# A change to a kernel

A Trainium2 kernel in raw Bass. Each change is traced through the code before it is run; then its result is given, and at the end why.

## The inputs

From the reference program:

~~~python
kernel_name = 'mk_xattn_ffn_d1_seqx_r4_fd9c96'
~~~

The reference program's inputs, by name, type and shape:

~~~text
x: float32 [4, 512, 512]
ctx_2048: float32 [4, 512, 512]
mask_BxSx4224_bf0: bool [4, 512, 1056]
L0_xattn_wq: float32 [512, 512]
L0_xattn_wk: float32 [512, 512]
L0_xattn_wv: float32 [512, 512]
L0_xattn_wo: float32 [512, 512]
L0_ffn_gate_w: float32 [64, 512]
L0_ffn_gate_up_proj: float32 [64, 512, 384]
L0_ffn_down_proj: float32 [64, 192, 512]
L0_ffn_shared_gate_w: float32 [384, 512]
L0_ffn_shared_up_w: float32 [384, 512]
L0_ffn_shared_down_w: float32 [512, 384]
~~~

## The kernel

This version passes the check below. Parts that the changes do not touch are left out, as marked.

~~~python
from contextlib import ExitStack
import numpy as np
import concourse.bass as bass
from concourse import mybir
F32 = mybir.dt.float32
F32R = mybir.dt.float32r
BF16 = mybir.dt.bfloat16
I32 = mybir.dt.int32
U32 = mybir.dt.uint32
ALU = mybir.AluOpType
ACT = mybir.ActivationFunctionType
AX = mybir.AxisListType
P = 128
B, S, D = 4, 512, 512
T = B * S
C = D // P
NT = S // P
KV = 2 * S
E, K, CAP = 64, 6, 128
I = 192
SI = 2 * I
EPS = 1e-5
SCALE = float(D) ** -0.5
ROWS = T + CAP
OVER = float(1 << 20)
BANKS = 4
FIRST = [("xnT", i) for i in range(NT)] + [("q", m) for m in range(C)] + [("k", m) for m in range(C)] + [("v", 0)]
def groups_of(more):
    nxt = more * 1
    return (
        [("pT", n) for n in range(6)] + [("v", 1), ("pT", 6), ("pT", 7), ("v", 2), ("v", 3)]
        + [("av", 0), ("av", 1)] + [("xnT", 0), ("xnT", 1)] * nxt + [("av", 2), ("av", 3)]
        + [("xnT", 2), ("xnT", 3)] * nxt + [("wo", i) for i in range(NT)]
        + [("q", 0), ("q", 1)] * nxt + [("x2T", i) for i in range(NT)] + [("q", 2), ("q", 3)] * nxt
        + ([("logitsT", 0), ("k", 0), ("logits", 0), ("k", 1), ("k", 2), ("k", 3), ("v", 0), ("pos", 0), ("pos", 1)]
           if more else [("logits", 0), ("logits", 1), ("pos", 0), ("tab", 0), ("tabw", 0)])
    )
GROUPS = {"first": FIRST, True: groups_of(True), False: groups_of(False)}
PER = len(GROUPS[True])
assert PER % BANKS == 0
AT = {key: {name: n for n, name in enumerate(groups)} for key, groups in GROUPS.items()}
SPLIT = {key: [g for g in groups if g[0] in ("xnT", "q", "k", "v", "pT", "av", "x2T")]
         for key, groups in GROUPS.items()}
SPLIT_AT = {key: {name: n for n, name in enumerate(groups)} for key, groups in SPLIT.items()}
FIRST_ITEMS = ["wq'", "wk'", "gate", "ctxT'", "wv'"]
ITEMS = ["ctx", "wo", "ctxT'", "wq'", "wk'", "wv'"]
LAST_ITEMS = ["ctx", "wo", "sg", "su", "sd"]
POINTS = 4 + 3 + 2 * C
AT_ONCE = 4
WSLOT = {"wq'": 0, "wk'": 1, "wv'": 0, "wo": 1}
def place(b, key, group):
    return AT[key][group] if key == "first" else len(FIRST) + b * PER + AT[key][group]
def split_place(b, key, group):
    if key == "first":
        return SPLIT_AT[key][group]
    return len(SPLIT["first"]) + b * len(SPLIT[True]) + SPLIT_AT[key][group]
def item_index(key, name):
    if key == "first":
        return FIRST_ITEMS.index(name)
    return len(FIRST_ITEMS) + (ITEMS if key else LAST_ITEMS).index(name)
def item_place(b, key, name):
    return item_index(key, name) + (0 if key == "first" else b * len(ITEMS))
def attention_and_router(nc, ctx, sem, t, table, x2_rows, second_sum, x2T_kept, kept):
    def sb(name, shape, dt=F32):
        return ctx.enter_context(nc.sbuf_tensor(name, shape, dt))
    def pair(name, shape):
        return sb(name + "_hi", shape, F32R), sb(name + "_lo", shape, F32R)
# ... lines 68 to 92 left out
    before = sb("before", [P, P], BF16)
# ... lines 94 to 117 left out
    earlier = sb("earlier", [P, NT + 1, E], BF16)
# ... lines 119 to 122 left out
    def plain(h):
        return h.bitcast(F32)
    def three(operand):
        return tuple(h[:, 0:3, :] for h in operand)
# ... lines 127 to 137 left out
    bank = ctx.enter_context(nc.psum_tensor("bank", [P, BANKS, 512], F32))
    scores = ctx.enter_context(nc.psum_tensor("scores", [P, 2, KV], F32))
# ... lines 140 to 193 left out
    def flat(operand):
        return tuple(h[:, :, :].rearrange("p c n -> p (c n)") for h in operand)
    def weight(name):
        return tuple(h[:, WSLOT[name], :].rearrange("p (c n) -> p c n", n=D) for h in w)
    def item_dest(name):
        if name in WSLOT:
            return tuple(h[:, WSLOT[name], :] for h in w)
        if name == "gate":
            return gate[:, :, 0, :], gate[:, :, 1, :]
        if name in ("sg", "su"):
            return kept.sg if name == "sg" else kept.su
        if name == "sd":
            return tuple(h.rearrange("p c n -> p (c n)") for h in kept.sd)
        return flat({"ctxT'": ctxT, "ctx": cx}[name])
    def item_stage(key, name):
        to = stage[:, item_index(key, name) % 2, :]
        if name == "gate":
            return to[:, 0:C * E].rearrange("p (c e) -> p c e", e=E)
        return to[:, 0:3 * D] if name in ("sg", "su", "sd") else to
    def split_dest(group):
        kind, n = group
        if kind in ("xnT", "x2T"):
            return tuple(h[:, :, n * P:(n + 1) * P] for h in (xnT if kind == "xnT" else x2T))
        if kind == "pT":
            i, c = n // 2, (n % 2) * 4
            return tuple(h[:, c:c + 4, i * P:(i + 1) * P] for h in pT)
        to = {"q": qT, "k": kT, "v": v, "av": qT}[kind]
        return tuple(h[:, n:n + 1, :] for h in to)
    def bank_of(key, group):
        return bank[:, (AT[key][group] + (0 if key == "first" else len(FIRST))) % BANKS, :]
    def split_source(key, group):
        inner = P if group[0] in ("xnT", "x2T", "pT") else 512
        return bank_of(key, group).rearrange("p (c n) -> p c n", n=inner)
# ... lines 227 to 293 left out
        def link(ins):
            steps[0] += 1
            ins.then_inc(pool_step, 1)
            pool.wait_ge(pool_step, steps[0])
# ... lines 298 to 321 left out
        def first_norm(n):
            pool.wait_ge(var_ready, n + 1)
            pool.tensor_tensor(rstd[:, :], veps[:, :], half[:, :], ALU.pow).then_inc(rstd_ready, 1)
# ... lines 325 to 356 left out
        def high_item(b, key, name):
            n = item_index(key, name)
            loads = n // 2 + 1 if key == "first" else b * (len(ITEMS) // 2) + n // 2 + 1
            act.wait_ge(stage_loaded[n % 2], loads * 16)
            act.activation(item_dest(name)[0], item_stage(key, name), ACT.Copy).then_inc(item_high, 1)
        def after(b, key, group):
            act.wait_ge(group_full, place(b, key, group) + 1)
        def high(b, key, group):
            after(b, key, group)
            act.activation(split_dest(group)[0], split_source(key, group), ACT.Copy).then_inc(high_done, 1)
        def exp(b, i):
            act.wait_ge(negmax_ready, b * NT + i + 1)
            act.activation(pbuf[:, i % 2, :], scores[:, i % 2, :], ACT.Exp,
                           bias=negmax[:, i:i + 1], scale=SCALE,
                           accum_out=rowsum[:, i:i + 1]).then_inc(exp_done, 1)
        def body(b, more):
            def h(*groups):
                for group in groups:
                    high(b, more, group)
# ... lines 376 to 442 left out
        def first_high(c):
            act.wait_ge(stage_loaded[0] if c == C - 1 else wq_loaded[c], 16)
            part = slice(c * D, (c + 1) * D)
            return act.activation(item_dest("wq'")[0][:, part], item_stage("first", "wq'")[:, part], ACT.Copy)
# ... lines 447 to 469 left out
    def vector(dve, two):
        step = [0]
        def link(ins):
            step[0] += 1
            ins.then_inc(vec_step, 1)
            dve.wait_ge(vec_step, step[0])
        def low_item(b, key, name):
            dve.wait_ge(item_high, item_place(b, key, name) + 1)
            hi, lo = item_dest(name)
            dve.tensor_tensor(lo, item_stage(key, name), hi.bitcast(F32),
                              ALU.subtract).then_inc(item_low, 1)
        def low(b, key, group):
            dve.wait_ge(high_done, split_place(b, key, group) + 1)
            hi, lo = split_dest(group)
            dve.tensor_tensor(lo, split_source(key, group), hi.bitcast(F32),
                              ALU.subtract).then_inc(group_taken, 1)
        def layernorm_stats(by_tile=False):
            for i in range(NT):
                if by_tile:
                    dve.wait_ge(x_tile_loaded[i], 16)
                last = dve.bn_stats(stats[:, i, :], xn[:, i, :])
            link(last)
            for i in range(NT):
                last = dve.bn_aggr(mv[:, i, :], stats[:, i, :])
            link(last)
            dve.tensor_scalar(veps[:, :], mv[:, :, 1], EPS, None, ALU.add).then_inc(var_ready, 1)
        def layernorm_apply():
            for i in range(NT):
                dve.tensor_scalar(xn[:, i, :], xn[:, i, :], mv[:, i, 0:1], rstd[:, i:i + 1],
                                  ALU.subtract, ALU.mult).then_inc(xn_ready, 1)
        def maximum(b, i):
            dve.wait_ge(scores_full, b * NT + i + 1)
            link(dve.reduce_max(mx[:, i:i + 1], scores[:, i % 2, :], AX.X))
            dve.tensor_scalar(negmax[:, i:i + 1], mx[:, i:i + 1], -SCALE, None,
                              ALU.mult).then_inc(negmax_ready, 1)
        def last_routes(b, after):
# ... lines 506 to 561 left out
            link(dve.tensor_tensor(tmp[:, 1, :], added, kept.tab[:, :, 0], ALU.add))
            link(dve.tensor_tensor(kept.idx_all[:, 0:E], tmp[:, 1, :], tmp[:, 0, :], ALU.subtract))
            dve.nop().then_inc(group_taken, 1)
            dve.nop().then_inc(kept.idx_ready, 1)
# ... lines 566 to 576 left out
            for n in range(2):
                dve.wait_ge(hot_w_high, n + 1)
                of_n = slice(n * 2 * K, (n + 1) * 2 * K)
                dve.tensor_tensor(hot_w[:, of_n, 1, :], hot[:, of_n, :],
                                  hot_w[:, of_n, 0, :].bitcast(F32), ALU.subtract).then_inc(hot_w_ready, 1)
            two.dve_prologue(dve)
            after(("tabw", 0))
# ... lines 584 to 588 left out
        def body(b, more):
            def after(group):
                dve.wait_ge(group_full, place(b, more, group) + 1)
            def l(*groups):
                for group in groups:
                    low(b, more, group)
            def second_norm(i):
                dve.wait_ge(rstd_ready, b * (NT + 1) + 1 + (1 if more else 0) + i + 1)
                dve.tensor_scalar(x2[:, i, :], res[:, i, :], mv2[:, i, 0:1], rstd2[:, i:i + 1],
                                  ALU.subtract, ALU.mult).then_inc(x2_ready, 1)
            l(("pT", 0), ("pT", 1))
            maximum(b, 2)
# ... lines 601 to 743 left out
    def tensor(pe, two):
        def cols(n, width=P):
            return slice(n * width, (n + 1) * width)
        ALL = slice(None)
        def project(b, key, *groups, pace=False):
            for group in groups:
                kind, m = group
                wt = weight("w" + kind + "'")
                claim(b, key, group)
                if kind == "v":
                    terms = [(at(xnT, ALL, c, cols(m)), at(wt, ALL, c, ALL)) for c in range(C)]
                else:
                    terms = [(at(wt, ALL, c, cols(m)), at(xnT, ALL, c, ALL)) for c in range(C)]
                chain(key, group, terms, pace)
        def at(operand, *index):
            return tuple(h[index] for h in operand)
        def claim(b, key, group):
            pe.wait_ge(group_taken, place(b, key, group) + 1)
        def taken(b, key, group):
            pe.wait_ge(group_taken, place(b, key, group) + 1 + BANKS)
        def item(b, key, name):
            pe.wait_ge(item_low, item_place(b, key, name) + 1 + 2)
        def chain(key, group, terms, pace):
            for n, (still, moving) in enumerate(terms):
                last = product(pe, bank_of(key, group), still, moving, n == 0, n == len(terms) - 1)
                if pace and n == len(terms) - 2:
                    last.then_inc(paced, 1)
            last.then_inc(group_full, 1)
        def transposes(b, key, group, source):
            claim(b, key, group)
            for j in range(4):
                last = pe.transpose(bank_of(key, group)[:, cols(j)], source[:, cols(j)], ident[:, :])
            last.then_inc(group_full, 1)
        def scores_of(b, i, new_keys=None):
            if i >= 2:
                pe.wait_ge(exp_done, b * NT + i - 1)
            for half_, keys in ((0, ctxT), (1, kT)):
                if half_ and new_keys:
                    new_keys()
                for c in range(C):
                    last = product(pe, scores[:, i % 2, cols(half_, S)], at(qT, ALL, c, cols(i)),
                                   at(keys, ALL, c, ALL), c == 0, c == C - 1)
                    if i >= 2 and c == C - 2:
                        last.then_inc(paced, 1)
            last.then_inc(scores_full, 1)
# ... lines 789 to 817 left out
                for k in range(K):
                    a = i * K + k
                    last = pe.matmul(bank_of(False, ("tab", 0))[:, 0:E], at_slot[:, a, :],
                                     hot_tok[:, a, :], start=a == 0, stop=a == NT * K - 1)
            last.then_inc(group_full, 1)
            two.pe_gate(pe, 3)
            two.pe_up(pe, 3)
            two.pe_prologue(pe)
            claim(b, False, ("tabw", 0))
            for a in range(NT * K):
                if a % (2 * K) == 0:
                    pe.wait_ge(hot_w_ready, a // (2 * K) + 1)
                last = pe.matmul(bank_of(False, ("tabw", 0))[:, 0:2 * E], at_slot[:, a, :],
                                 hot_w[:, a, :, :].rearrange("p h e -> p (h e)"),
                                 start=a == 0, stop=a == NT * K - 1)
            last.then_inc(group_full, 1)
        def body(b, more):
            def pT_of(i):
                pe.wait_ge(exp_done, b * NT + i + 1)
                for n in (2 * i, 2 * i + 1):
                    transposes(b, more, ("pT", n), pbuf[:, i % 2, cols(n % 2, 512)])
            def next_xnT(*tiles):
                for i in tiles:
                    pe.wait_ge(xn_ready, (b + 1) * NT + i + 1)
                    transposes(b, more, ("xnT", i), xn[:, i, :])
            pT_of(0)
            scores_of(b, 2)
            pT_of(1)
            scores_of(b, 3)
            pT_of(2)
            project(b, more, ("v", 1), pace=True)
            pT_of(3)
            project(b, more, ("v", 2), ("v", 3), pace=True)
            item(b, more, "ctx")
            taken(b, more, ("pT", 2 * NT - 1))
            for m in range(C):
                claim(b, more, ("av", m))
                for c in range(2 * C):
                    if m == 0 and c == C:
                        taken(b, more, ("v", C - 1))
                    last = product(pe, bank_of(more, ("av", m)), at(cx if c < C else v, ALL, c % C, cols(m)),
                                   at(pT, ALL, c, ALL), c == 0, c == 2 * C - 1)
                    if c % C == C - 2:
                        last.then_inc(paced, 1)
                last.then_inc(group_full, 1)
                if more and m == 1:
                    next_xnT(0, 1)
            if more:
                next_xnT(2, 3)
            item(b, more, "wo")
            wo = weight("wo")
            for i in range(NT):
                claim(b, more, ("wo", i))
                for c in range(C):
                    if i == 0:
                        taken(b, more, ("av", c))
                    last = product(pe, bank_of(more, ("wo", i)), at(qT, ALL, c, cols(i)),
                                   at(wo, ALL, c, ALL), c == 0, c == C - 1)
                last.then_inc(group_full, 1)
            if more:
                taken(b, more, ("xnT", NT - 1))
                item(b, more, "wq'")
                project(b, more, ("q", 0), ("q", 1))
            if not more:
                item(b, more, "sd")
                two.pe_gate(pe, 0)
            for i in range(NT):
                pe.wait_ge(x2_ready, b * NT + i + 1)
                transposes(b, more, ("x2T", i), x2[:, i, :])
            if not more:
                last_routes(b)
                return
            if more:
                project(b, more, ("q", 2), ("q", 3))
            taken(b, more, ("x2T", NT - 1))
            claim(b, more, ("logitsT", 0))
            for c in range(C):
                last = product(pe, bank_of(more, ("logitsT", 0))[0:E, :], (gate[:, c, 0, :], gate[:, c, 1, :]),
                               at(x2T, ALL, c, ALL), c == 0, c == C - 1)
            last.then_inc(group_full, 1)
            if more:
                item(b, more, "wk'")
                project(b, more, ("k", 0))
            pe.wait_ge(logitsT_ready, b + 1)
            transposes(b, more, ("logits", 0), xn[:, 0, :])
            if more:
                project(b, more, ("k", 1), ("k", 2), ("k", 3))
                item(b, more, "wv'")
                project(b, more, ("v", 0))
                taken(b, more, ("q", 3))
                scores_of(b + 1, 0, lambda: taken(b, more, ("k", 3)))
            for i in range(NT):
                if i % 2 == 0:
                    pe.wait_ge(chosen_ready, b + 1)
                    claim(b, more, ("pos", i // 2))
                pos = bank_of(more, ("pos", i // 2))[:, cols(i % 2, E)]
                pe.matmul(pos, before[:, :], chosen_b[:, i, :], start=True, stop=False)
                last = pe.matmul(pos, ones[:, :], earlier[:, i, :], start=False, stop=True)
                if i % 2:
                    last.then_inc(group_full, 1)
            if more:
                scores_of(b + 1, 1)
        pe.wait_ge(const_ready, 2)
        for n in range(24):
            pe.transpose(scores[:, 0, cols(n % 4)], ident[:, :], ident[:, :])
        for i in range(NT):
            pe.wait_ge(xn_ready, i + 1)
            transposes(0, "first", ("xnT", i), xn[:, i, :])
        wq = weight("wq'")
        pe.wait_ge(high_done, NT)
        pe.wait_ge(item_high, 1)
        for turn, (still, moving) in enumerate(((wq[0], xnT[0]), (wq[0], xnT[1]), (wq[1], xnT[0]))):
            if turn == 1:
                taken(0, "first", ("xnT", NT - 1))
            if turn == 2:
                item(0, "first", "wq'")
            for m in range(C):
                if turn == 0:
                    claim(0, "first", ("q", m))
                for c in range(C):
                    last = pe.matmul(bank_of("first", ("q", m)), still[:, c, cols(m)], moving[:, c, :],
                                     start=turn == 0 and c == 0, stop=turn == 2 and c == C - 1)
                if turn == 2:
                    last.then_inc(group_full, 1)
        item(0, "first", "wk'")
        project(0, "first", *[("k", m) for m in range(C)])
        item(0, "first", "wv'")
        project(0, "first", ("v", 0))
        taken(0, "first", ("q", C - 1))
        item(0, "first", "ctxT'")
        scores_of(0, 0, lambda: taken(0, "first", ("k", C - 1)))
        scores_of(0, 1)
        for b in range(B - 1):
            body(b, True)
        body(B - 1, False)
    return Programs(sync, gpsimd, scalar, vector, tensor)
def product(pe, out, still, moving, first, last):
    pe.matmul(out, still[0], moving[0], start=first, stop=False)
    pe.matmul(out, still[0], moving[1], start=False, stop=False)
    return pe.matmul(out, still[1], moving[0], start=False, stop=last)
GU = C * 2 * I
HP = 2 * P
ROW = GU + D
RAW = 4
GU_SLOTS = 2
DN_SLOTS = 3
EO = 4
PAIRS = [(b, m) for b in (0, B - 1, *range(1, B - 1)) for m in range(3)]
LEAD_PAIRS = 4
LEAD_TILES = 2
TILES_OF = {b: [(b, i) for i in range(NT)] for b in range(B)}
def shared_events(batches):
    order, tiles = [], list(TILES_OF[0][LEAD_TILES:])
    for b in batches:
        halves = [(side, n) for n, pair in enumerate(PAIRS) if pair[0] == b and n >= LEAD_PAIRS
                  for side in ("gate", "up")]
        while tiles:
            order += [halves.pop(0), ("down", tiles.pop(0))]
        order += halves
        tiles = list(TILES_OF[b])
    return order + [("down", tile) for tile in tiles]
LAST = B - 2
STAGE_EVENTS = shared_events((B - 1, *range(1, LAST)))
TAIL_EVENTS = [(side, n) for n, pair in enumerate(PAIRS) if pair[0] == LAST for side in ("gate", "up")] + \
    [("down", tile) for tile in TILES_OF[LAST]]
EVENTS = STAGE_EVENTS + TAIL_EVENTS
EVENT_AT, BEGUN_AT = {}, {}
for _k, _event in enumerate(STAGE_EVENTS):
    EVENT_AT[3 * _k + (_event[0] != "down")] = _event
    if _event[0] != "down":
        BEGUN_AT[3 * _k] = _event
assert max(EVENT_AT) < E - 4
for _k, _event in enumerate(TAIL_EVENTS[:2]):
    BEGUN_AT[E - 4 + 2 * _k], EVENT_AT[E - 3 + 2 * _k] = _event, _event
for _k, _event in enumerate(TAIL_EVENTS[2:]):
    EVENT_AT[E + _k] = _event
STEPS = max(EVENT_AT) + 2
SPLITS = {}
_at = 0
for _n in range(LEAD_PAIRS - 1, len(PAIRS)):
    _before = PAIRS[(_n // 3 - 1) * 3][0]
    _at = max(_at + 1, EVENTS.index(("down", TILES_OF[_before][-1])))
    if ("up", _n) in EVENTS:
        _at = max(_at, EVENTS.index(("up", _n)))
    SPLITS[EVENTS[_at]] = _n
EVENT_STEP = {event: step for step, event in EVENT_AT.items()}
SETS = [("shared", tile) for tile in TILES_OF[0][:LEAD_TILES]]
for _e in range(E):
    SETS.append(("expert", _e))
    if _e in EVENT_AT and EVENT_AT[_e][0] == "down":
        SETS.append(("shared", EVENT_AT[_e][1]))
CHAINED = len(SETS)
SETS += [("shared", tile) for tile in TILES_OF[LAST]]
SET_NO = {what: r for r, what in enumerate(SETS)}
assert len(SETS) == E + T // P and len(SETS) % 2 == 0
PIECES = [("gu", 0, 0), ("gu", 0, 1), ("gu", 1, 0), ("gu", 1, 1), ("dn", 0, 0), ("gu", 2, 0), ("gu", 2, 1),
          ("dn", 1, 0), ("dn", 2, 0)]
LEAD = len(PIECES)
for _e in range(3, E):
    PIECES += [("gu", _e, 0), ("gu", _e, 1), ("dn", _e, 0)]
PIECE_NO = {piece: n for n, piece in enumerate(PIECES)}
def experts(nc, ctx, sem, t, table, x2_rows, second_sum, x2T_kept, kept):
    def sb(name, shape, dt=F32):
        return ctx.enter_context(nc.sbuf_tensor(name, shape, dt))
    KB = 256
    HALF = GU // 2
    def halves(t):
        return t[:, 0:HALF], t[:, HALF:GU]
    raw = [sb(f"raw{n}", [P, ROW]) for n in range(2)]
    rest = [sb(f"rest{n}", [P, D]) for n in range(2)]
    gu = [(halves(sb("gu_hi0", [P, GU], F32R)), halves(sb("gu_lo0", [P, GU], F32R)))]
    raw.append(sb("raw2", [P, ROW]))
    sb("above_raw2", [P, D])
    gu_hi1 = sb("gu_hi1", [P, GU], F32R)
    sb("above_gu_hi1", [P, D])
    ssilu, shid, products = [], [], []
    for to, name in ((ssilu, "ssilu"), (shid, "shid")):
        for n in range(2):
            sb(f"above_{name}{n}", [P, 3 * D])
            to.append(sb(f"{name}{n}", [P, D])[:, :])
    raw.append(sb("raw3", [P, ROW]))
    sb("above_raw3", [P, D])
    dn_lo2 = sb("dn_lo2", [P, D], F32R)
    gu_lo1 = [sb("gu_lo1_0", [P, HALF], F32R)[:, :]]
    silu = [sb("silu0", [P, KB])]
    dn = [(sb(f"dn_hi{n}", [P, 2 * D], F32R), sb(f"dn_lo{n}", [P, D], F32R)) for n in range(2)]
    gu_lo1.append(sb("gu_lo1_1", [P, HALF], F32R)[:, :])
    silu.append(sb("silu1", [P, KB]))
    gu.append((halves(gu_hi1), gu_lo1))
    for n, above in enumerate((3, 3, 15, 7)):
        sb(f"above_product{n}", [P, above * D])
        products.append(sb(f"product{n}", [P, D])[:, :])
    kept.products = products
    xg = sb("xg", [P, 3, D])
    hid = sb("hid", [P, 2, HP])
    hidT = sb("hidT_hi", [P, 2, HP], F32R), sb("hidT_lo", [P, 2, HP], F32R)
    eo_more = sb("eo", [P, 2, D])
    eo = products[2:4] + [eo_more[:, n, :] for n in range(2)]
    xgT = sb("xgT_hi", [P, 2, D], F32R), sb("xgT_lo", [P, 2, D], F32R)
    dn.append((sb("dn_hi2", [P, 2 * D], F32R), dn_lo2))
    ident, tab, idx_all = kept.ident, kept.tab, kept.idx_all
    ps_hidT = ctx.enter_context(nc.psum_tensor("ps_hidT", [P, 512], F32))
    ps_xgT = ctx.enter_context(nc.psum_tensor("ps_xgT", [P, 512], F32))
    ps_dn = ctx.enter_context(nc.psum_tensor("ps_dn", [P, 2, 512], F32))
    ps_gu = ctx.enter_context(nc.psum_tensor("ps_gu", [P, 2, 512], F32))
    ps_sh = ctx.enter_context(nc.psum_tensor("ps_sh", [P, 2, 512], F32))
    raw_loaded = [sem(f"raw_loaded{n}") for n in range(RAW)]
    rest_loaded = [sem(f"rest_loaded{n}") for n in range(2)]
    gathered = [sem(f"gathered{n}") for n in range(3)]
    weights_high = sem("weights_high")
    weights_split = sem("weights_split")
    xgT_full = sem("xgT_full")
    xgT_high = sem("xgT_high")
    xgT_low = sem("xgT_low")
    gu_full = sem("gu_full")
    silu_ready = sem("silu_ready")
    hid_made = sem("hid_made")
    hidT_full = sem("hidT_full")
    hidT_high = sem("hidT_high")
    hidT_low = sem("hidT_low")
    sgate_full = sem("sgate_full")
    sup_full = sem("sup_full")
    ssilu_ready = sem("ssilu_ready")
    shid_made = sem("shid_made")
    shidT_high = sem("shidT_high")
    shidT_low = sem("shidT_low")
    dn_full = sem("dn_full")
    eo_ready = sem("eo_ready")
    added = [sem("added0"), sem("added1")]
    last_summed = sem("last_summed")
    summed = sem("summed")
    def gate_up_of(n, part):
        return raw[n % RAW][:, part * HALF:(part + 1) * HALF]
    def rest_rows(n):
        return (slice(0, I - P), slice(I - P, P))[::1 if n % 2 == 0 else -1]
    def cols(n, width=P):
        return slice(n * width, (n + 1) * width)
    def pair_banks(n):
        return ps_gu if n in (0, 2, len(PAIRS) - 2) else ps_sh
    def banks_before(n):
        return max(0, n - 1) if n < LEAD_PAIRS or n == len(PAIRS) - 1 else n
    def load_weights(sp, n):
        if n >= RAW:
            sp.wait_ge(weights_split, PIECE_NO["dn", n - RAW, 0] + 1)
        sp.dma_start(raw[n % RAW][:, :], t["expert"][n]).then_inc(raw_loaded[n % RAW], 16)
        if n % 2 == 0:
            if n >= 4:
                sp.wait_ge(weights_split, PIECE_NO["dn", n - 3, 0] + 1)
            sp.dma_start(rest[n // 2 % 2][:, :], t["rest"][n // 2]).then_inc(rest_loaded[n // 2 % 2], 16)
    def load_x2T(sp, b):
        for h in range(2):
            to = kept.x2T[b][h].rearrange("p c n -> p (c n)") if b >= 2 else \
                kept.x2T[b][h][:, :, :].rearrange("p c n -> p (c n)")
            sp.dma_start(to.bitcast(F32), x2T_kept[b, h]).then_inc(kept.x2T_loaded[b // 2], 16)
    def before_last_rows(sp):
        sp.wait_ge(kept.slots_free, B)
        sp.dma_start(tab[:, :, :].rearrange("p e b -> p (e b)"),
                     table.rearrange("(s e) b -> s (e b)", s=CAP)).then_inc(kept.tab_loaded, 16)
        sp.wait_ge(kept.group_full, kept.attended)
        load_x2T(sp, 0)
        sp.wait_ge(kept.item_low, kept.shared_split)
        load_weights(sp, 0)
        load_weights(sp, 1)
    def sync(sp):
        sp.wait_ge(kept.group_full, kept.projected)
        load_weights(sp, 2)
        sp.wait_ge(sup_full, 3)
        load_x2T(sp, 1)
        sp.wait_ge(kept.routed, 1)
        for n in range(3, 7):
            load_weights(sp, n)
        for e in range(E):
            if e == E - 12:
                sp.wait_ge(sup_full, 6)
                load_x2T(sp, 2)
            if e + 7 < E:
                load_weights(sp, e + 7)
    def gpsimd(pool):
        def index(what):
            kind, n = what
            n = n if kind == "expert" else E + n[0] * NT + n[1]
            return bass.IndirectOffsetOnAxis(ap=idx_all[:, n:n + 1], axis=0)
        def gather(e):
            if e >= E:
                return
            if e >= 3:
                pool.wait_ge(xgT_full, e - 2)
            pool.indirect_dma_start(out=xg[:, e % 3, :], out_offset=None, in_=x2_rows,
                                    in_offset=index(("expert", e))).then_inc(gathered[e % 3], 16)
        def add_rows(what):
            r = SET_NO[what]
            if r >= 2:
                pool.wait_ge(added[r % 2], r // 2 * 16)
            pool.wait_ge(eo_ready, r + 1)
            pool.indirect_dma_start(out=(t["out"], second_sum)[r % 2], out_offset=index(what),
                                    in_=eo[r % EO], in_offset=None,
                                    compute_op=ALU.add).then_inc(added[r % 2], 16)
        pool.wait_ge(kept.x2_stored, 16 * NT * B)
        pool.wait_ge(kept.base_stored, 16 * NT * (B + 1))
        pool.wait_ge(kept.idx_ready, 1)
        for e in range(3):
            gather(e)
        pool.wait_ge(kept.sum_cleared, 32)
        gather(3)
        add_rows(("shared", (0, 0)))
        gather(4)
        gather(5)
        add_rows(("shared", (0, 1)))
        gather(6)
        for e in range(E):
            gather(e + 7)
            add_rows(("expert", e))
            if e in EVENT_AT and EVENT_AT[e][0] == "down":
                add_rows(("shared", EVENT_AT[e][1]))
        def merge(first, past):
            return pool.dma_start(t["out"][first * S:past * S, :], second_sum[first * S:past * S, :],
                                  accum_op=ALU.add, max_dma_last_dim=4 * 2048)
        for n in range(2):
            pool.wait_ge(added[n], CHAINED // 2 * 16)
        merge(LAST, LAST + 1).then_inc(last_summed, 16)
        merge(0, LAST).then_inc(summed, 16)
        merge(LAST + 1, B).then_inc(summed, 16)
        pool.wait_ge(last_summed, 16)
        for tile in TILES_OF[LAST]:
            r = SET_NO["shared", tile]
            pool.wait_ge(eo_ready, r + 1)
            pool.indirect_dma_start(out=t["out"], out_offset=index(("shared", tile)), in_=eo[r % EO],
                                    in_offset=None, compute_op=ALU.add).then_inc(summed, 16)
        pool.wait_ge(summed, 32 + 16 * NT)
    def act_weights(act, first, past):
        for kind, n, part in PIECES[first:past]:
            act.wait_ge(raw_loaded[n % RAW], n // RAW * 16 + 16)
            if kind == "gu":
                act.activation(gu[n % GU_SLOTS][0][part], gate_up_of(n, part), ACT.Copy).then_inc(weights_high, 1)
            else:
                hi, (own_rows, _) = dn[n % DN_SLOTS][0], rest_rows(n)
                act.activation(hi[:, 0:D], raw[n % RAW][:, GU:ROW], ACT.Copy)
                act.wait_ge(rest_loaded[n // 2 % 2], n // 4 * 16 + 16)
                act.activation(hi[own_rows, D:2 * D], rest[n // 2 % 2][own_rows, :], ACT.Copy).then_inc(weights_high, 1)
    def act_silu(act, n):
        act.wait_ge(sgate_full, n + 1)
        if n >= 2:
            act.wait_ge(shid_made, n - 1)
        act.activation(ssilu[n % 2], pair_banks(n)[:, 0, :], ACT.Silu).then_inc(ssilu_ready, 1)
    def act_high(act, n):
        act.wait_ge(shid_made, n + 1)
        act.activation(kept.shidT[0][:, n % 3, :], shid[n % 2], ACT.Copy).then_inc(shidT_high, 1)
    def scalar(act):
        def high_xgT(e):
            act.wait_ge(xgT_full, e + 1)
            act.activation(xgT[0][:, e % 2, :], ps_xgT[:, :], ACT.Copy).then_inc(xgT_high, 1)
        def high_hidT(e):
            act.wait_ge(hidT_full, e + 1)
            act.activation(hidT[0][:, e % 2, :], ps_hidT[:, 0:HP], ACT.Copy).then_inc(hidT_high, 1)
        def gate(e):
            act.wait_ge(gu_full, e + 1)
            act.activation(silu[e % 2][:, 0:I], ps_gu[:, e % 2, 0:I], ACT.Silu).then_inc(silu_ready, 1)
        def out_rows(what):
            r = SET_NO[what]
            act.wait_ge(dn_full, r + 1)
            if r >= EO:
                act.wait_ge(added[r % 2], (r // 2 - 1) * 16)
            scale = tab[:, what[1], 1:2] if what[0] == "expert" else 1.0
            act.activation(eo[r % EO], ps_dn[:, r % 2, :], ACT.Copy, scale=scale).then_inc(eo_ready, 1)
        act_silu(act, 3)
        high_xgT(0)
        out_rows(("shared", (0, 0)))
        gate(0)
        high_xgT(1)
        act.wait_ge(kept.routed, 1)
        act_weights(act, 4, 5)
        high_xgT(2)
        out_rows(("shared", (0, 1)))
        act_weights(act, 5, 7)
        gate(1)
        high_xgT(3)
        high_hidT(0)
        act_weights(act, 7, LEAD)
        def step(e):
            kind, n = EVENT_AT[e - 1] if e - 1 in EVENT_AT else (None, None)
            if kind == "down":
                out_rows(("shared", n))
            elif kind == "gate":
                act_silu(act, n)
            if e + 1 < E:
                high_hidT(e + 1)
            if e < E:
                out_rows(("expert", e))
            if e + 3 < E:
                act_weights(act, PIECE_NO["gu", e + 3, 0], PIECE_NO["gu", e + 3, 0] + 1)
            if e + 2 < E:
                gate(e + 2)
            if e + 3 < E:
                act_weights(act, PIECE_NO["gu", e + 3, 1], PIECE_NO["gu", e + 3, 1] + 1)
            if e + 4 < E:
                high_xgT(e + 4)
            if (kind, n) in SPLITS:
                act_high(act, SPLITS[kind, n])
            if e + 3 < E:
                act_weights(act, PIECE_NO["dn", e + 3, 0], PIECE_NO["dn", e + 3, 0] + 1)
        for e in range(STEPS):
            step(e)
    def subtract(dve, lo, x, hi):
        return dve.tensor_tensor(lo, x, hi.bitcast(F32), ALU.subtract)
    def dve_weights(dve, first, past):
        for kind, n, part in PIECES[first:past]:
            dve.wait_ge(weights_high, PIECE_NO[kind, n, part] + 1)
            if kind == "gu":
                hi, lo = gu[n % GU_SLOTS]
                subtract(dve, lo[part], gate_up_of(n, part), hi[part]).then_inc(weights_split, 1)
            else:
                (hi, lo), (own_rows, other_rows) = dn[n % DN_SLOTS], rest_rows(n)
                subtract(dve, lo[:, :], raw[n % RAW][:, GU:ROW], hi[:, 0:D])
                subtract(dve, hi[other_rows, D:2 * D], rest[n // 2 % 2][own_rows, :],
                         hi[own_rows, D:2 * D]).then_inc(weights_split, 1)
    def dve_hid(dve, n):
        dve.wait_ge(ssilu_ready, n + 1)
        dve.wait_ge(sup_full, n + 1)
        if n >= 2:
            dve.wait_ge(shidT_high, n - 1)
        dve.tensor_tensor(shid[n % 2], ssilu[n % 2], pair_banks(n)[:, 1, :],
                          ALU.mult).then_inc(shid_made, 1)
    def dve_low(dve, n):
        dve.wait_ge(shidT_high, n + 1)
        subtract(dve, kept.shidT[1][:, n % 3, :], shid[n % 2],
                 kept.shidT[0][:, n % 3, :]).then_inc(shidT_low, 1)
    def low_xgT(dve, e):
        dve.wait_ge(xgT_high, e + 1)
        subtract(dve, xgT[1][:, e % 2, :], ps_xgT[:, :], xgT[0][:, e % 2, :]).then_inc(xgT_low, 1)
    def up(dve, e):
        dve.wait_ge(silu_ready, e + 1)
        dve.tensor_tensor(hid[:, e % 2, 0:I], silu[e % 2][:, 0:I], ps_gu[:, e % 2, I:2 * I], ALU.mult)
        dve.tensor_tensor(hid[:, e % 2, I:HP], silu[e % 2][:, P:I], ps_gu[:, e % 2, I + P:2 * I],
                          ALU.mult).then_inc(hid_made, 1)
    def dve_prologue(dve):
        low_xgT(dve, 0)
        dve_hid(dve, 3)
        dve_weights(dve, 2, 4)
        up(dve, 0)
        low_xgT(dve, 1)
    def vector(dve):
        def low_hidT(e):
            dve.wait_ge(hidT_high, e + 1)
            subtract(dve, hidT[1][:, e % 2, :], ps_hidT[:, 0:HP], hidT[0][:, e % 2, :]).then_inc(hidT_low, 1)
        dve_weights(dve, 4, 5)
        low_xgT(dve, 2)
        dve_weights(dve, 5, 7)
        up(dve, 1)
        low_xgT(dve, 3)
        low_hidT(0)
        dve_weights(dve, 7, LEAD)
        def step(e):
            kind, n = EVENT_AT[e - 1] if e - 1 in EVENT_AT else (None, None)
            if kind == "up":
                dve_hid(dve, n)
            if e + 1 < E:
                low_hidT(e + 1)
            if e + 3 < E:
                dve_weights(dve, PIECE_NO["gu", e + 3, 0], PIECE_NO["gu", e + 3, 0] + 1)
            if e + 2 < E:
                up(dve, e + 2)
            if e + 3 < E:
                dve_weights(dve, PIECE_NO["gu", e + 3, 1], PIECE_NO["gu", e + 3, 1] + 1)
            if e + 4 < E:
                low_xgT(dve, e + 4)
            if (kind, n) in SPLITS:
                dve_low(dve, SPLITS[kind, n])
            if e + 3 < E:
                dve_weights(dve, PIECE_NO["dn", e + 3, 0], PIECE_NO["dn", e + 3, 0] + 1)
        for e in range(STEPS):
            step(e)
    def pe_half(pe, n, side, full, chunks=(0, C)):
        b, m = PAIRS[n]
        x = kept.x2T[b]
        out = pair_banks(n)[:, side, :]
        if side == 0 and chunks[0] == 0:
            if b != B - 1 and m == 0:
                pe.wait_ge(kept.x2T_loaded[b // 2], 64 if b == 1 else 32)
            if n == len(PAIRS) - 2:
                pe.wait_ge(hid_made, E)
            elif banks_before(n):
                pe.wait_ge(shid_made, banks_before(n))
        w = (kept.sg, kept.su)[side]
        for c in range(*chunks):
            last = product(pe, out, [h[:, c * SI + m * P:c * SI + (m + 1) * P] for h in w],
                           [h[:, c, :] for h in x], c == 0, c == C - 1)
        if chunks[1] == C:
            last.then_inc(full, 1)
    def pe_gate(pe, n, chunks=(0, C)):
        pe_half(pe, n, 0, sgate_full, chunks)
    def pe_up(pe, n, chunks=(0, C)):
        pe_half(pe, n, 1, sup_full, chunks)
    def shared_down(pe, tile):
        b, i = tile
        r = SET_NO["shared", tile]
        if i == 0:
            pe.wait_ge(shidT_low, max(n for n, pair in enumerate(PAIRS) if pair[0] == b) + 1)
        if r >= 2:
            pe.wait_ge(eo_ready, r - 1)
        for m in range(3):
            last = product(pe, ps_dn[:, r % 2, :], [h[:, m, cols(i)] for h in kept.shidT],
                           [h[:, m, :] for h in kept.sd], m == 0, m == 2)
        last.then_inc(dn_full, 1)
    def rows(pe, e):
        pe.wait_ge(gathered[e % 3], e // 3 * 16 + 16)
        if e:
            pe.wait_ge(xgT_low, e)
        for c in range(C):
            last = pe.transpose(ps_xgT[:, cols(c)], xg[:, e % 3, cols(c)], ident[:, :])
        last.then_inc(xgT_full, 1)
    def gate_up(pe, e):
        pe.wait_ge(xgT_low, e + 1)
        if e < 2:
            pe.wait_ge(shid_made, 3)
        else:
            pe.wait_ge(hid_made, e - 1)
        w = gu[e % GU_SLOTS]
        for c in range(C):
            if c % 2 == 0:
                pe.wait_ge(weights_split, PIECE_NO["gu", e, c // 2] + 1)
            last = product(pe, ps_gu[:, e % 2, 0:2 * I], [h[:, e % 2, cols(c)] for h in xgT],
                           [h[c // 2][:, cols(c % 2, 2 * I)] for h in w], c == 0, c == C - 1)
        last.then_inc(gu_full, 1)
    def pe_prologue(pe):
        rows(pe, 0)
        shared_down(pe, (0, 0))
        gate_up(pe, 0)
        rows(pe, 1)
    def tensor(pe):
        def transpose_hidden(e):
            pe.wait_ge(hid_made, e + 1)
            if e:
                pe.wait_ge(hidT_low, e)
            for c in range(2):
                last = pe.transpose(ps_hidT[:, cols(c)], hid[:, e % 2, cols(c)], ident[:, :])
            last.then_inc(hidT_full, 1)
        def down(e):
            r = SET_NO["expert", e]
            pe.wait_ge(hidT_low, e + 1)
            pe.wait_ge(weights_split, PIECE_NO["dn", e, 0] + 1)
            pe.wait_ge(eo_ready, r - 1)
            out = ps_dn[:, r % 2, :]
            (h_hi, h_lo), (w_hi, w_lo) = [h[:, e % 2, :] for h in hidT], dn[e % DN_SLOTS]
            product(pe, out, (h_hi[:, 0:P], h_lo[:, 0:P]), (w_hi[:, 0:D], w_lo[:, :]), True, False)
            pe.matmul(out, h_hi[:, P:HP], w_hi[:, D:2 * D], start=False, stop=False)
            pe.matmul(out, h_lo[:, P:HP], w_hi[:, D:2 * D], start=False, stop=True).then_inc(dn_full, 1)
        rows(pe, 2)
        shared_down(pe, (0, 1))
        gate_up(pe, 1)
        rows(pe, 3)
        pe.wait_ge(kept.routed, 1)
        transpose_hidden(0)
        def step(e):
            if e < E:
                down(e)
            if e + 1 < E:
                transpose_hidden(e + 1)
            if e + 2 < E:
                gate_up(pe, e + 2)
            if e + 4 < E:
                rows(pe, e + 4)
            (kind, n), chunks = (None, None), (0, C // 2)
            if e in BEGUN_AT:
                kind, n = BEGUN_AT[e]
            elif e in EVENT_AT:
                (kind, n), chunks = EVENT_AT[e], (C // 2 if e < E else 0, C)
            if kind == "gate":
                pe_gate(pe, n, chunks)
            elif kind == "up":
                pe_up(pe, n, chunks)
            elif kind == "down":
                shared_down(pe, n)
        for e in range(STEPS):
            step(e)
    two = Programs(sync, gpsimd, scalar, vector, tensor)
    two.before_last_rows = before_last_rows
    two.act_weights, two.act_silu, two.act_high = act_weights, act_silu, act_high
    two.dve_weights, two.dve_hid, two.dve_low, two.dve_prologue = dve_weights, dve_hid, dve_low, dve_prologue
    two.pe_gate, two.pe_up, two.pe_prologue = pe_gate, pe_up, pe_prologue
    return two
class Programs:
    def __init__(self, sync, gpsimd, scalar, vector, tensor):
        self.sync, self.gpsimd, self.scalar, self.vector, self.tensor = sync, gpsimd, scalar, vector, tensor
class Kept:
    pass
def build(nc, t):
    table = nc.dram_tensor("table", (E * CAP, 2), F32, kind="Internal").ap()
    x2_rows = nc.dram_tensor("x2_rows", (ROWS, D), F32, kind="Internal").ap()
    second_sum = nc.dram_tensor("second_sum", (ROWS, D), F32, kind="Internal").ap()
    x2T_kept = nc.dram_tensor("x2T_kept", (B - 1, 2, P, C * S), F32, kind="Internal").ap()
    with ExitStack() as ctx:
        def sem(name):
            return ctx.enter_context(nc.semaphore(name))
        kept = Kept()
        kept.ident = ctx.enter_context(nc.sbuf_tensor("ident", [P, P], F32))
        kept.own = ctx.enter_context(nc.sbuf_tensor("own", [P, T // P], F32))
        kept.slot = ctx.enter_context(nc.sbuf_tensor("slot", [P, NT, K], I32))
        kept.rows = ctx.enter_context(nc.sbuf_tensor("rows", [P, NT, K, 2], F32))
        kept.tab = ctx.enter_context(nc.sbuf_tensor("tab", [P, E, 2], F32))
        kept.idx_all = ctx.enter_context(nc.sbuf_tensor("idx_all", [P, E + T // P], I32))
        kept.tab_loaded = sem("tab_loaded")
        with ExitStack() as memory:
            one = attention_and_router(nc, memory, sem, t, table, x2_rows, second_sum, x2T_kept, kept)
        with ExitStack() as memory:
            two = experts(nc, memory, sem, t, table, x2_rows, second_sum, x2T_kept, kept)
            block = memory.enter_context(nc.Block())
            @block.sync
            def _(sp):
                one.sync(sp, two.before_last_rows)
                two.sync(sp)
            @block.gpsimd
            def _(pool):
                one.gpsimd(pool)
                two.gpsimd(pool)
            @block.scalar
            def _(act):
                one.scalar(act, two)
                two.scalar(act)
            @block.vector
            def _(dve):
                one.vector(dve, two)
                two.vector(dve)
            @block.tensor
            def _(pe):
                one.tensor(pe, two)
                two.tensor(pe)
def kernel(x, ctx_2048, mask_BxSx4224_bf0, L0_xattn_wq, L0_xattn_wk, L0_xattn_wv, L0_xattn_wo,
           L0_ffn_gate_w, L0_ffn_gate_up_proj, L0_ffn_down_proj, L0_ffn_shared_gate_w,
           L0_ffn_shared_up_w, L0_ffn_shared_down_w):
    import concourse.bacc as bacc
    from concourse.bass_utils import run_bass_kernel_spmd
    def chunked(w):
        n = w.shape[1]
        return np.ascontiguousarray(w.reshape(-1, P, n).transpose(1, 0, 2).reshape(P, -1))
    def arr(a):
        return np.asarray(a)
    context = arr(ctx_2048)
    gate_up = arr(L0_ffn_gate_up_proj).reshape(E, C, P, 2 * I).transpose(0, 2, 1, 3).reshape(E, P, C * 2 * I)
    down = arr(L0_ffn_down_proj)
    arrays = {
        "x": np.ascontiguousarray(arr(x).reshape(T, D)),
        "ctx": np.ascontiguousarray(context.reshape(T, D)),
        "ctxT": np.stack([chunked(context[b].T) for b in range(B)]),
        "wqT": chunked(arr(L0_xattn_wq).T),
        "wkT": chunked(arr(L0_xattn_wk).T),
        "wvT": chunked(arr(L0_xattn_wv).T),
        "woT": chunked(arr(L0_xattn_wo).T),
        "gateT": chunked(arr(L0_ffn_gate_w).T),
        "shared_gate": chunked(arr(L0_ffn_shared_gate_w).T),
        "shared_up": chunked(arr(L0_ffn_shared_up_w).T),
        "shared_down": chunked(arr(L0_ffn_shared_down_w).T),
        "expert": np.concatenate([gate_up, down[:, 0:P]], axis=2),
        "rest": np.ascontiguousarray(down[:, P:I]).reshape(E // 2, P, D),
    }
    nc = bacc.Bacc("TRN2", target_bir_lowering=False, num_devices=1)
    t = {name: nc.dram_tensor(name + "_in", a.shape, mybir.dt.from_np(a.dtype), kind="ExternalInput").ap()
         for name, a in arrays.items()}
    t["out"] = nc.dram_tensor("out_rows", (ROWS, D), F32, kind="ExternalOutput").ap()
    build(nc, t)
    r = run_bass_kernel_spmd(nc, [{name + "_in": a for name, a in arrays.items()}], core_ids=[0])
    return r.results[0]["out_rows"][0:T].reshape(B, S, D)
~~~

## The check

Each version is built for the chip and then run in the instruction-level simulator with its race detector on. The run must end, and the outputs must be finite and agree with the reference within bounds. A version can fail by a data race, a semaphore race, a deadlock, NaN or inf, wrong values, a read of memory that it has not written, or a refusal by the build. The simulator fills memory that was never written with NaN and refuses most reads of bytes that still belong to an earlier tile.

## Change 1, to the kernel above

~~~diff
--- before.py
+++ after.py
@@ -1013,6 +1013,7 @@
 PIECES = [("gu", 0, 0), ("gu", 0, 1), ("gu", 1, 0), ("gu", 1, 1), ("dn", 0, 0), ("gu", 2, 0), ("gu", 2, 1),
           ("dn", 1, 0), ("dn", 2, 0)]
 LEAD = len(PIECES)
+POOL_RESTS = 3
 for _e in range(3, E):
     PIECES += [("gu", _e, 0), ("gu", _e, 1), ("dn", _e, 0)]
 PIECE_NO = {piece: n for n, piece in enumerate(PIECES)}
@@ -1066,6 +1067,7 @@
     gathered = [sem(f"gathered{n}") for n in range(3)]
     weights_high = sem("weights_high")
     weights_split = sem("weights_split")
+    rest_split = sem("rest_split")
     xgT_full = sem("xgT_full")
     xgT_high = sem("xgT_high")
     xgT_low = sem("xgT_low")
@@ -1102,7 +1104,7 @@
         sp.dma_start(raw[n % RAW][:, :], t["expert"][n]).then_inc(raw_loaded[n % RAW], 16)
         if n % 2 == 0:
             if n >= 4:
-                sp.wait_ge(weights_split, PIECE_NO["dn", n - 3, 0] + 1)
+                sp.wait_ge(rest_split, n - 2)
             sp.dma_start(rest[n // 2 % 2][:, :], t["rest"][n // 2]).then_inc(rest_loaded[n // 2 % 2], 16)
     def load_x2T(sp, b):
         for h in range(2):
@@ -1144,6 +1146,11 @@
                 pool.wait_ge(xgT_full, e - 2)
             pool.indirect_dma_start(out=xg[:, e % 3, :], out_offset=None, in_=x2_rows,
                                     in_offset=index(("expert", e))).then_inc(gathered[e % 3], 16)
+        def rest_low(n):
+            hi, (own_rows, other_rows) = dn[n % DN_SLOTS][0], rest_rows(n)
+            pool.wait_ge(weights_high, PIECE_NO["dn", n, 0] + 1)
+            pool.tensor_tensor(hi[other_rows, D:2 * D], rest[n // 2 % 2][own_rows, :],
+                               hi[own_rows, D:2 * D].bitcast(F32), ALU.subtract).then_inc(rest_split, 1)
         def add_rows(what):
             r = SET_NO[what]
             if r >= 2:
@@ -1169,6 +1176,8 @@
             add_rows(("expert", e))
             if e in EVENT_AT and EVENT_AT[e][0] == "down":
                 add_rows(("shared", EVENT_AT[e][1]))
+            if POOL_RESTS <= e + 3 < E:
+                rest_low(e + 3)
         def merge(first, past):
             return pool.dma_start(t["out"][first * S:past * S, :], second_sum[first * S:past * S, :],
                                   accum_op=ALU.add, max_dma_last_dim=4 * 2048)
@@ -1267,9 +1276,10 @@
                 subtract(dve, lo[part], gate_up_of(n, part), hi[part]).then_inc(weights_split, 1)
             else:
                 (hi, lo), (own_rows, other_rows) = dn[n % DN_SLOTS], rest_rows(n)
-                subtract(dve, lo[:, :], raw[n % RAW][:, GU:ROW], hi[:, 0:D])
-                subtract(dve, hi[other_rows, D:2 * D], rest[n // 2 % 2][own_rows, :],
-                         hi[own_rows, D:2 * D]).then_inc(weights_split, 1)
+                if n < POOL_RESTS:
+                    subtract(dve, hi[other_rows, D:2 * D], rest[n // 2 % 2][own_rows, :],
+                             hi[own_rows, D:2 * D]).then_inc(rest_split, 1)
+                subtract(dve, lo[:, :], raw[n % RAW][:, GU:ROW], hi[:, 0:D]).then_inc(weights_split, 1)
     def dve_hid(dve, n):
         dve.wait_ge(ssilu_ready, n + 1)
         dve.wait_ge(sup_full, n + 1)
@@ -1395,6 +1405,7 @@
             r = SET_NO["expert", e]
             pe.wait_ge(hidT_low, e + 1)
             pe.wait_ge(weights_split, PIECE_NO["dn", e, 0] + 1)
+            pe.wait_ge(rest_split, e + 1)
             pe.wait_ge(eo_ready, r - 1)
             out = ps_dn[:, r % 2, :]
             (h_hi, h_lo), (w_hi, w_lo) = [h[:, e % 2, :] for h in hidT], dn[e % DN_SLOTS]
~~~

### Trace

1. The diff in order.
- `POOL_RESTS = 3` is a new constant.
- `rest_split` is a new semaphore.
- In `load_weights`, the guard on reloading `rest[n // 2 % 2]` becomes `rest_split >= n - 2`. It was `weights_split >= PIECE_NO["dn", n - 3, 0] + 1`.
- Pool gains `rest_low(n)`. It waits on `weights_high`, reads `rest` and `hi[own_rows, D:2*D]`, writes `hi[other_rows, D:2*D]` and increments `rest_split`.
- Pool's expert loop calls `rest_low(e + 3)` after the adds of trip e.
- `dve_weights` does the rest part only for n = 0, 1, 2, with a `rest_split` increment, and then the `lo` part with `weights_split`.
- PE `down(e)` also waits for `rest_split >= e + 1`.

2. Operands of the new Pool instruction. All are SBUF: `rest` F32, `hi` F32R viewed as F32 on input, and an F32R output. For n = 3, `rest_rows` gives own rows 64:128 and other rows 0:64; for n = 4 they are swapped. Both inputs start at one partition and the output starts 64 partitions away. The Trainium skill says each core works on its native 16 partitions for `tensor_tensor`, and it does not say whether an output may start elsewhere. This stays a modest doubt about the build, not a finding. No PSUM is touched and no SBUF is added.

3. Data for `rest_low(3)`. `PIECES` numbers dn0 = 4, gu2 = 5 and 6, dn1 = 7, dn2 = 8, gu3 = 9 and 10, dn3 = 11. The wait is `weights_high >= 12`. ACT attaches that increment to its last write, on `hi[own_rows, D:2*D]`, after `rest_loaded[1] >= 16`. Both Pool inputs are therefore written. The output rows of `dn[0]` were last read by `down(0)`. ACT does piece 11 after `out_rows(("expert", 0))`, which waits for `dn_full`, so that read is over. These accesses close.

4. Can the new waits form a cycle? Pool trip 0 needs `xgT_full >= 5` from PE step 0, `eo_ready >= 3` from ACT step 0, and `weights_high >= 12` from ACT step 0. None needs expert 4's weights. PE first needs Pool's increment in `down(3)`. SP's load 6 needs `rest_split >= 4`, supplied by trip 0, and ACT uses expert 6 only in step 3. At the end, `rest_low(63)` is in trip 60 and `down(63)` comes at PE step 63. A shared down add in trip e needs ACT step e + 1, which needs no rest beyond those of earlier trips. No cycle appears.

5. Counts on `rest_split`. DVE is meant to give 1, 2, 3 for n = 0, 1, 2, and Pool gives 4 upward, to 64. The total matches `down(63)` waiting for 64. A count identifies its producer only if DVE's increments all precede Pool's first. Is DVE's n = 2 increment, or even n = 1, ordered before Pool's n = 3?

6. DVE's printed order in `vector` is `dve_weights(4, 5)` (rest 0), `low_xgT(2)`, `dve_weights(5, 7)`, `up(1)`, `low_xgT(3)`, `low_hidT(0)`, then `dve_weights(7, LEAD)`, which holds rests 1 and 2. The question becomes whether Pool's `rest_low(3)` depends on anything DVE does after `low_hidT(0)`.

7. Dependencies of ACT step 0:
- `high_hidT(1)` needs `hidT_full >= 2`. PE `transpose_hidden(1)` waits for `hid_made >= 2` (`up(1)`) and `hidT_low >= 1` (`low_hidT(0)`).
- `out_rows(expert 0)`, r = 2, needs `down(0)`: `hidT_low >= 1`, `weights_split >= 5`, `rest_split >= 1`.
- `gate(2)` needs `gate_up(2)`: `xgT_low >= 3`, `hid_made >= 1`, and `weights_split >= 6` and 7.
- `high_xgT(4)` needs `rows(4)`: `xgT_low >= 4` (`low_xgT(3)`) and a gather.
- Pieces 9, 10 and 11 need `raw_loaded[3] >= 16` and `rest_loaded[1] >= 16`, both from loads issued before load 4's rest.
Every DVE item named lies at or before `low_hidT(0)`.

8. The rest of the Pool chain: `gather(7)` waits for `xgT_full >= 5`; `add_rows(("expert", 0))` waits for `added[0] >= 16` and `eo_ready >= 3`. `EVENT_AT` has no key 0, because its first key is 1, so trip 0 has no shared add. Nothing here reaches DVE's rests 1 or 2. They and Pool's rest 3 are concurrent; only rest 0 precedes, through `weights_split >= 5`.

9. Which waits can the wrong increments meet? SP's load 4 waits first for `weights_split >= 5`, then starts the raw load, then waits for `rest_split >= 2`. The intended second increment is DVE's n = 1. With DVE at 1, Pool's n = 3 can make it 2. SP then reloads `rest[0]` while DVE's n = 1 subtraction may still read `rest[0][own_rows]`. Nothing else in that load orders them, since the old `weights_split` guard of 8 is gone. This is an ambiguous wait, with a possible data race behind it.

10. Other waits. `down(1)` waits for `weights_split >= 8` before `rest_split >= 2`. DVE's `lo` increment follows its rest increment, so data there is safe, although the count may already include Pool's. `down(2)` is alike, with 9. `down(3)` and load 6 want 4, which needs all three of DVE's and Pool's first: Pool's second increment, n = 4, requires ACT step 1, whose `high_hidT(2)` needs `hidT_low >= 2`. `low_hidT(1)` on DVE comes after rest 2, so it cannot substitute. From there on the counter has one producer.

11. Could timing hide it? In the likely schedule DVE does rests 1 and 2 soon after `low_hidT(0)`, well before ACT finishes dn3, so values would probably be right. A detector that asks for an ordering between increments and waits sees the missing edge whatever the timing. The semaphore fault is met at the first increments of `rest_split` and leads; the overwrite of `rest[0]` is its consequence. The lesser doubt is a build refusal over Pool's partition shift. The forecast is a semaphore race on `rest_split`, between DVE's rests 1 and 2 and Pool's rest 3.

Verdict before the run: it fails with a semaphore race (chance of passing: 10 in 100).

### Result

The version failed with a data race.

~~~text
RaceCondition: Serialization hazard (Pool instruction with Q7 core 4 reading SBUF partitions 64-79 then Pool instruction with Q7 core 0 reading SBUF partitions 64-79): the earlier instruction completes at semaphore $157 >= 48 and engine Pool has only waited for $157 >= 32 when the current instruction issues; two Q7 cores both reading, or both writing, the same 16 SBUF partitions at the same time can corrupt data and hang the Pool engine (seen on trn2 hardware). Make the Pool engine wait for the earlier instruction's completion before it issues the current one.
Earlier instruction:
I-801 :  PL DMACopy out=[dt.float32@xg_set:[[1536, 128], [1, 512]]] in=[dt.float32@x2_rows_set:[[512, 2176], [1, 512]], dt.int32@idx_all_set+6:[[80, 128], [1, 1]], R[Pool_last_index_799]] queue=qPoolDynamic mode=Copy oob_is_err=True cce_op=AluOpType.bypass single_packet=False ant_dge_precooked=False  update:S[gathered0]+=16
Current instruction:
I-812 :  PL TensorTensor wait:S[weights_high]>=12 out=[dt.float32r@dn_hi0_set+512:[[1024, 64], [1, 512]]] in=[dt.float32@rest1_set+32768:[[512, 64], [1, 512]], dt.float32@dn_hi0_set+66048:[[1024, 64], [1, 512]]] op=AluOpType.subtract  update:S[rest_split]++1
~~~

## Trying a fix

Semaphore $157 is `gathered0`: the earlier instruction is `gather(6)`, due at 48, while Pool knows only 32, from `gather(3)`. Its index column is read natively, partitions 64-79 by core 4. `rest_low(3)` has inputs starting at 64, so core 0 reads those partitions. The `rest_low(e + 3)` call set this off. Gathers 5 and 7 and the latest add on each `added` semaphore are equally open, and a later gather or add can overlap an unfinished `rest_low`. With `rest` packed as it is, the odd-row shift stays, so completion waits on both sides are the cure tried here, rather than another operand placement. Steps 5 to 9 also name an unordered `rest_split`: Pool must see DVE's three increments before adding its own.

~~~diff
--- before.py
+++ after.py
@@ -1149,7 +1149,14 @@
         def rest_low(n):
             hi, (own_rows, other_rows) = dn[n % DN_SLOTS][0], rest_rows(n)
+            pool.wait_ge(rest_split, n)
+            for g in range(n + 2, min(n + 5, E)):
+                pool.wait_ge(gathered[g % 3], g // 3 * 16 + 16)
+            issued = SET_NO["expert", n - 2]
+            for q in range(2):
+                pool.wait_ge(added[q], (issued + 1 - q) // 2 * 16)
             pool.wait_ge(weights_high, PIECE_NO["dn", n, 0] + 1)
             pool.tensor_tensor(hi[other_rows, D:2 * D], rest[n // 2 % 2][own_rows, :],
                                hi[own_rows, D:2 * D].bitcast(F32), ALU.subtract).then_inc(rest_split, 1)
+            pool.wait_ge(rest_split, n + 1)
         def add_rows(what):
             r = SET_NO[what]
~~~

Every gather and add issued before `rest_low` is then complete, and the subtraction is complete before Pool's next instruction. Waiting for 3 first also puts Pool's increments after DVE's, so SP's wait for 2 means rest 1. The risks are a wrong count or a cycle; for n = 3 the added counts are 32 and 16, and the DMAs waited on are already issued. DVE's rest 2 precedes its step 0 and needs none of Pool's rests. A hidden fault in the shifted output remains possible. Chance of passing: 85 in 100.

The patched version passed the check.

The pass confirms the completion waits and leaves no race reported on `rest_split`; the patched version was not run on a chip. It cures the fault but adds more order than needed: for even n the inputs of `rest_low` start at partition 0, so its reads are native and its two sets of waits are not needed against the index reads of the gathers and adds. It gives up Pool's overlap with gathers and adds. No run tested `pool.wait_ge(rest_split, n)` alone.

## Why change 1 failed

The rule comes from the message: two Q7 cores must not both read, or both write, the same 16 partitions at once. The GPSIMD page of the Trainium skill adds that consecutive Pool instructions are no barrier between cores. Before the change DVE did this subtraction, and Pool's expert loop issued DMAs with no compute of its own. A chip could be harmed: the message reports corruption and a hang of the Pool engine on trn2.

The trace in hindsight. Step 2 went wrong. It noted "own rows 64:128" and each core's "native 16 partitions", then worried about an output start that differs from the inputs. It never asked which core reads partition 64 in `rest_low(3)`, or which Pool instructions could still be running.

Steps 3 and 8 followed data dependencies and the waits of `gather(7)` and `add_rows`, but no step asked whether `gather(6)` had completed. Printed code shows it: `gather` only starts the DMA, and the wait for its third completion in slot 0 is PE's `gathered[e % 3], e // 3 * 16 + 16` at e = 6.

The semaphore race of steps 5 to 9 holds up on recount. No run reported it: the first stopped on the Pool pair, and the patched version orders Pool's first increment of `rest_split` after DVE's three. An increment that a wait did not count is safe when it is ordered after those that the wait counted, and that is now so for SP's wait for 2. Step 11 was wrong to rank this race first: the run stopped when `rest_low(3)` issued, before Pool's first increment of `rest_split`.

To carry over. When compute is moved to Pool, work out from each operand's start partition which Q7 core reads and which writes each 16 partitions, in that instruction and in the gathers, indirect adds and other Pool compute that may be in flight beside it. Where two different cores both read, or both write, the same 16 partitions, look for a wait on Pool that shows the earlier instruction complete before the later one issues.
